# A change to a kernel

A Trainium2 kernel in raw Bass. Each change is traced through the code before it is run; then its result is given, and at the end why.

## The inputs

The reference program's inputs, by name, type and shape:

~~~text
L0_attn_hidden: float32 [1, 1024, 256]
L0_attn_time_maa_x: float32 [1, 1, 256]
L0_attn_time_maa_w: float32 [1, 1, 256]
L0_attn_time_maa_k: float32 [1, 1, 256]
L0_attn_time_maa_v: float32 [1, 1, 256]
L0_attn_time_maa_r: float32 [1, 1, 256]
L0_attn_time_maa_g: float32 [1, 1, 256]
L0_attn_time_maa_w1: float32 [256, 160]
L0_attn_time_maa_w2: float32 [5, 32, 256]
L0_attn_time_decay: float32 [1, 1, 256]
L0_attn_time_decay_w1: float32 [256, 64]
L0_attn_time_decay_w2: float32 [64, 256]
L0_attn_time_faaaa: float32 [4, 64]
L0_attn_W_r: float32 [256, 256]
L0_attn_W_k: float32 [256, 256]
L0_attn_W_v: float32 [256, 256]
L0_attn_W_g: float32 [256, 256]
L0_attn_W_o: float32 [256, 256]
L0_attn_ln_gamma: float32 [256]
L0_attn_ln_beta: float32 [256]
L0_ffn_SU_ug: float32 [256]
L0_ffn_SU_dp: float32 [1024]
L0_ffn_Wscale_ug: float32 [2048]
L0_ffn_Wscale_dp: float32 [256]
L0_ffn_W_up: float32 [1024, 256]
L0_ffn_W_gate: float32 [1024, 256]
L0_ffn_W_down: float32 [256, 1024]
~~~

## The kernel

This version passes the check below. Parts that the changes do not touch are left out, as marked.

~~~python
from contextlib import ExitStack
import concourse.bass as bass
from concourse import mybir
F32 = mybir.dt.float32
F32R = mybir.dt.float32r
U32 = mybir.dt.uint32
ACT = mybir.ActivationFunctionType
ALU = mybir.AluOpType
T = 1024
C = 256
P = 128
CH = C // P
HS = 64
HEADS = C // HS
TG = 256
G = T // TG
Q = 128
J = TG // Q
DMIX = 32
DDEC = 64
INTER = 1024
IT = INTER // P
LEVELS = [1, 2, 4, 8, 16, 32, 64]
HALF = Q // 2
# ... lines 25 to 28 left out
_at = 0
for _name, _n in [("maa_x", CH), ("maa_w", CH), ("maa_k", CH), ("maa_r", CH), ("maa_v", CH), ("maa_g", CH),
                  ("decay", CH), ("u", CH), ("gamma", CH), ("beta", CH), ("su_ug", CH), ("ws_up", IT),
                  ("ws_gate", IT), ("su_dp", IT)]:
# ... lines 33 to 38 stand in the diff
MIX_BANK = {"w": 6, "k": 1, "r": 0, "v": 7, "g": 5}
DEC1_BANK = 6
# ... lines 41 to 43 left out
DIAG_BANK = 0
KT_BANK = 1
OUT_BANK = 2
STATE_BANK = [0, 4]
NT_BANK = 3
WO_BANK = 2
# ... lines 50 to 55 stand in the diff
        eng.wait_ge(sem, value)
def build(nc, d):
    with ExitStack() as ctx:
        def sb(name, shape, dt=F32):
            return ctx.enter_context(nc.sbuf_tensor(name, shape, dt))
        def sem(name):
            return ctx.enter_context(nc.semaphore(name))
        def moment_tiles(name, n):
            return {k: sb(f"{name}_{k}", [P, n]) for k in ("sum", "diff", "m2", "sq", "mean", "var", "m2n")}
        bank = [ctx.enter_context(nc.psum_tensor(f"bank{i}", [P, 512], F32)) for i in range(8)]
        xT = sb("xT", [P, CH, TG + 1])
        xtok = sb("xtok", [P, J, C])
# ... lines 68 to 70 left out
        w2g = sb("w2g", [DMIX, C])
        dw1 = sb("dw1", [P, CH, DDEC])
        dw2 = sb("dw2", [DDEC, C])
# ... lines 74 to 86 stand in the diff
        mixed = sb("mixed", [P, 2, CH, TG])
        xm = {n: sb(f"x_{n}", [P, CH, TG]) for n in MIXES}
        zt = sb("zt", [P, TG])
# ... lines 90 to 93 left out
        kq = sb("kq", [P, CH, TG])
        rq = sb("rq", [P, CH, 2, TG])
        ruk = sb("ruk", [P, CH, TG])
# ... lines 97 to 105 left out
        norm = sb("norm", [P, J, C])
        nT = sb("nT", [P, CH, TG])
        og = sb("og", [P, CH, TG])
        res = sb("res", [P, J, C])
        stat1 = sb("stat1", [P, J, 6])
        m1 = moment_tiles("m1", J)
        rs1 = sb("rs1", [P, J])
        y = sb("y", [P, J, C])
        wsu = sb("wsu", [P, 2 * IT])
        sdu = sb("sdu", [P, IT])
        ya = sb("ya", [P, TG])
        yu = sb("yu", [P, CH, TG])
        xh = [sb(f"xh_{n}", [P, CH, TG], F32R) for n in ("hi", "lo")]
# ... lines 119 to 132 stand in the diff
        xT_loaded = sem("xT_loaded")
        xtok_loaded = sem("xtok_loaded")
# ... lines 135 to 169 left out
        norm_ready = sem("norm_ready")
# ... lines 171 to 173 left out
        wo_psum = sem("wo_psum")
        res_ready = sem("res_ready")
        var1_ready = sem("var1_ready")
        rs1_ready = sem("rs1_ready")
        y_ready = sem("y_ready")
        scales_ready = sem("scales_ready")
        wd_step = sem("wd_step")
        wd_psum = sem("wd_psum")
        wd_ready = sem("wd_ready")
        yT_psum = sem("yT_psum")
        ya_ready = sem("ya_ready")
        yu_ready = sem("yu_ready")
        xh_psum = sem("xh_psum")
# ... lines 187 to 197 stand in the diff
        rs2_ready = sem("rs2_ready")
        out_ready = sem("out_ready")
# ... lines 200 to 208 left out
        def vcol(name, i, lo=0, hi=P):
            return vec[lo:hi, VEC[name] + i:VEC[name] + i + 1]
        now, before = xT[:, :, 1:TG + 1], xT[:, :, 0:TG]
        def flat(t):
            return t[:].rearrange("p c t -> p (c t)")
        def half(b, c):
            return bank[b][:, c * TG:(c + 1) * TG]
        def halves(b):
            return bank[b][:, :].rearrange("p (c t) -> p c t", c=2)
        block = ctx.enter_context(nc.Block())
        @block.sync
        def _(sp):
# ... lines 221 to 241 stand in the diff
                load_xT(g + 2)
# ... lines 243 to 247 left out
            for j in range(J):
                sp.wait_ge(out_ready, G + 1 + j)
                sp.dma_start(d["out"][:, (G - 1) * J + j, :], outs[:, j]).then_inc(stored, 16)
            sp.wait_ge(stored, 16 * (G + J))
        @block.gpsimd
        def _(pool):
            nc.gpsimd.memset(S[:], 0.0).then_inc(S_zeroed, 1)
            nc.gpsimd.memset(xT[:, :, 0:1], 0.0)
            nc.gpsimd.memset(neghalf[:], -0.5)
# ... lines 257 to 263 stand in the diff
                pool.wait_ge(mixed_ready, 5 * g + i + 1)
                wait_last(pool, {"w": dec1_psum, "k": k_psum, "r": r_psum, "v": v_psum, "g": g_psum}[MIXES[i]], g)
                nc.gpsimd.tensor_tensor(xm[MIXES[i]][:], mixed[:, i % 2], now, ALU.add).then_inc(xm_ready, 1)
# ... lines 267 to 277 left out
            def group_rsqrt(g):
                pool.wait_ge(gvar_ready, g + 1)
                wait_last(pool, norm_ready, g)
                nc.gpsimd.tensor_tensor(grs[:], gm["var"][:], neghalf[:], ALU.pow).then_inc(grs_ready, 1)
            def rsqrt1(g):
                pool.wait_ge(var1_ready, g + 1)
                wait_last(pool, y_ready, g)
                nc.gpsimd.tensor_tensor(rs1[:], m1["var"][:], neghalf[:, 0:J], ALU.pow).then_inc(rs1_ready, 1)
            def rsqrt2(r):
# ... lines 287 to 303 stand in the diff
                        for i in range(5):
                            mix_add(g + 1, i)
# ... lines 306 to 316 stand in the diff
        def _(act):
            act.dma_start(vec[:], d["vec"]).then_inc(L["vec"], 16)
# ... lines 319 to 333 stand in the diff
                nc.scalar.activation(zt[:], half(Z_BANK, 0), ACT.Tanh)
                nc.scalar.activation(ztg[:], bank[Z_BANK][0:DMIX, TG:2 * TG], ACT.Tanh).then_inc(z_tanh, 1)
            def decay_tanh(g):
                act.wait_ge(dec1_psum, g + 1)
                wait_last(act, dec2_psum, g)
                nc.scalar.activation(tdec[:], bank[DEC1_BANK][0:DDEC, 0:TG], ACT.Tanh).then_inc(dec1_tanh, 1)
            def k_out(g):
# ... lines 341 to 343 left out
                nc.scalar.copy(kq[:], halves(PROJ_BANK["k"])).then_inc(k_ready, 1)
# ... lines 345 to 354 left out
            def r_out(g):
# ... lines 356 to 358 left out
                for e in range(2):
                    lo, hi = e * HS, (e + 1) * HS
                    last = nc.scalar.copy(rq[lo:hi, :, e], halves(PROJ_BANK["r"])[lo:hi])
                last.then_inc(r_ready, 1)
            def v_out(g):
                act.wait_ge(v_psum, g + 1)
                wait_last(act, st_psum, 2 * g)
                nc.scalar.copy(vs[:], halves(PROJ_BANK["v"])).then_inc(v_ready, 1)
            def g_out(g):
                act.wait_ge(g_psum, g + 1)
                wait_last(act, og_ready, g)
                nc.scalar.activation(gT[:], halves(PROJ_BANK["g"]), ACT.Silu).then_inc(g_ready, 1)
            def bonus_out(g):
                act.wait_ge(bonus_psum, g + 1)
                wait_last(act, diag_written, g)
                nc.scalar.copy(bonus[:], bank[DIAG_BANK][:, 0:J * CH * 2].rearrange("p (a e) -> p a e", e=2)).then_inc(
                    bonus_copied, 1)
            def kT_out(g):
                act.wait_ge(kT_psum, g + 1)
                wait_last(act, st_psum, 2 * g)
                nc.scalar.copy(kT[:], bank[KT_BANK][:].rearrange("p (j c n) -> p j c n", j=J, c=CH)).then_inc(kT_ready, 1)
# ... lines 380 to 386 left out
            def y_signed(r):
                act.wait_ge(yT_psum, r + 1)
                act.wait_ge(yu_ready, r)
                nc.scalar.activation(ya[:], half(FFN_BANK, 0), ACT.Copy, scale=vcol("su_ug", 0)).then_inc(ya_ready, 1)
            def x_rotated(r):
                act.wait_ge(xh_psum, r + 1)
                act.wait_ge(ug_psum, IT * r)
                s = 1.0 / (C ** 0.5 * FFN_SCALE)
                nc.scalar.mul(xh[0][:, 0], half(FFN_BANK, 0), s)
                nc.scalar.mul(xh[0][:, 1], half(FFN_BANK, 1), -s).then_inc(xh_ready, 1)
            def silu(r, it):
                act.wait_ge(ug_psum, IT * r + it + 1)
                act.wait_ge(h_ready, IT * r + max(it - 1, 0))
                nc.scalar.activation(sg[:, it % 2], half(UG_BANK[it % 2], 1), ACT.Silu,
                                     scale=wsu[:, IT + it:IT + it + 1]).then_inc(silu_ready, 1)
# ... lines 402 to 421 stand in the diff
                    v_out(1)
# ... lines 423 to 438 left out
            nc.scalar.activation(zt[:], rq[:, 0, 0], ACT.Tanh).then_inc(tanh_loaded, 1)
# ... lines 440 to 446 stand in the diff
            r_out(0)
            v_out(0)
            g_out(0)
            turn(0, first=True)
            act.wait_ge(scales_ready, 1)
            with act.Fori(1, G - 1) as g:
# ... lines 453 to 460 stand in the diff
                dve.wait_ge(xT_loaded, 16 * g + 16)
                nc.vector.tensor_tensor(xx[:], before, now, ALU.subtract).then_inc(xx_done, 1)
                dve.wait_ge(xx_done, g + 1)
                wait_last(dve, z_psum, g)
                for c in range(CH):
                    last = nc.vector.scalar_tensor_tensor(xxx[:, c], xx[:, c], vcol("maa_x", c), now[:, c],
                                                          ALU.mult, ALU.add)
                last.then_inc(xxx_ready, 1)
            def mix(g, i):
                dve.wait_ge(mix_psum, 5 * g + i + 1)
                wait_last(dve, xm_ready, 5 * g + max(i - 1, 0))
                for c in range(CH):
                    last = nc.vector.scalar_tensor_tensor(mixed[:, i % 2, c], half(MIX_BANK[MIXES[i]], c),
                                                          vcol("maa_" + MIXES[i], c), xx[:, c], ALU.add, ALU.mult)
                last.then_inc(mixed_ready, 1)
# ... lines 476 to 483 left out
            def diagonal(g):
                dve.wait_ge(bonus_copied, g + 1)
# ... lines 486 to 492 stand in the diff
                Ln = LEVELS[n]
                nb = TG // (2 * Ln)
# ... lines 495 to 501 left out
                for e in range(2):
                    lo, hi = e * HS, (e + 1) * HS
# ... lines 504 to 514 left out
                nc.vector.copy_predicated(
# ... lines 516 to 518 left out
                    bank[LEVEL_BANK[n % 2]][:].rearrange("p (a b l) -> p a b l", a=m, l=Ln)).then_inc(A_copied, 1)
            def state(g, j):
# ... lines 521 to 524 left out
                for c in range(CH):
                    for e in range(2):
                        lo, hi = e * HS, (e + 1) * HS
# ... lines 528 to 531 left out
            def moments(g, stat, m, n, eps, parts_done, var_ready):
                nc.vector.tensor_tensor(m["sum"][:], stat[:, :, 1], stat[:, :, 4], ALU.add)
                nc.vector.tensor_tensor(m["diff"][:], stat[:, :, 1], stat[:, :, 4], ALU.subtract)
                nc.vector.tensor_tensor(m["m2"][:], stat[:, :, 2], stat[:, :, 5], ALU.add).then_inc(parts_done, 1)
                dve.wait_ge(parts_done, 2 * g + 1)
                nc.vector.tensor_scalar(m["mean"][:], m["sum"][:], 0.5, None, ALU.mult)
                nc.vector.scalar_tensor_tensor(m["sq"][:], m["diff"][:], 0.25, m["diff"][:], ALU.mult, ALU.mult)
                nc.vector.tensor_scalar(m["m2n"][:], m["m2"][:], 1.0 / n, eps, ALU.mult,
                                        ALU.add).then_inc(parts_done, 1)
                dve.wait_ge(parts_done, 2 * g + 2)
                nc.vector.tensor_tensor(m["var"][:], m["sq"][:], m["m2n"][:], ALU.add).then_inc(var_ready, 1)
# ... lines 543 to 547 left out
            def group_norm(g):
# ... lines 549 to 559 left out
                nc.vector.tensor_tensor(per_head(norm), heads_out, of_head(gm["mean"]), ALU.subtract).then_inc(centred, 1)
            def group_norm_apply(g):
                dve.wait_ge(centred, g + 1)
                dve.wait_ge(grs_ready, g + 1)
                nc.vector.tensor_tensor(per_head(norm), per_head(norm), of_head(grs), ALU.mult).then_inc(norm_ready, 1)
            def gate(g):
                dve.wait_ge(nT_ready, g + 1)
                dve.wait_ge(g_ready, g + 1)
                wait_last(dve, wo_psum, g)
                nc.vector.tensor_tensor(og[:], nT[:], gT[:], ALU.mult).then_inc(og_ready, 1)
            def residual1(g):
                dve.wait_ge(wo_psum, g + 1)
# ... lines 572 to 608 stand in the diff
                dve.wait_ge(ya_ready, r + 1)
                dve.wait_ge(xh_psum, r)
                nc.vector.scalar_tensor_tensor(yu[:, 0], half(FFN_BANK, 1), vcol("su_ug", 1), ya[:], ALU.mult, ALU.add)
                nc.vector.scalar_tensor_tensor(yu[:, 1], half(FFN_BANK, 1), vcol("su_ug", 1), ya[:], ALU.mult,
                                               ALU.subtract).then_inc(yu_ready, 1)
            def x_low(r):
                dve.wait_ge(xh_ready, r + 1)
                dve.wait_ge(ug_psum, IT * r)
                s = 1.0 / (C ** 0.5 * FFN_SCALE)
                for c in range(CH):
                    last = nc.vector.scalar_tensor_tensor(xh[1][:, c], half(FFN_BANK, c), -s if c else s,
                                                          xh[0][:, c].bitcast(F32), ALU.mult, ALU.subtract)
# ... lines 621 to 676 stand in the diff
                else:
# ... lines 678 to 692 stand in the diff
            dve.wait_ge(L["vec"], 16)
            nc.vector.tensor_scalar(wsu[:], vec[:, VEC["ws_up"]:VEC["ws_up"] + 2 * IT], FFN_SCALE, None, ALU.mult)
            nc.vector.tensor_scalar(sdu[:], vec[:, VEC["su_dp"]:VEC["su_dp"] + IT],
                                    1.0 / INTER ** 0.5, None, ALU.mult).then_inc(scales_ready, 1)
            dve.wait_ge(scales_ready, 1)
            dve.wait_ge(zeroed, 1)
# ... lines 699 to 708 stand in the diff
            turn(G - 1, last=True)
            x_low(G)
# ... lines 711 to 718 stand in the diff
                pe.wait_ge(L[name], count)
            def keep_warm(n):
                for _ in range(n):
                    nc.tensor.matmul(bank[LEVEL_BANK[0]][:, 0:C], S[:, 0], flat(S), start=True, stop=True)
            def z(g):
# ... lines 724 to 726 left out
                elif not isinstance(g, int):
                    pe.wait_ge(h_ready, IT * g)
# ... lines 729 to 734 left out
            def mix(g, i, early=False):
                n = MIXES[i]
                f = PART[n]
                if i == 0:
                    pe.wait_ge(z_tanh, g + 1)
                    if early:
                        pe.wait_ge(g_ready, 1)
                elif n == "k" and not early:
                    wait_last(pe, kT_ready, g)
                elif n == "r":
                    if early:
                        pe.wait_ge(bonus_copied, 1)
                    else:
                        wait_last(pe, S_ready, 2 * g)
                elif n == "v":
                    wait_last(pe, res2_ready, g)
                lo, hi = (0, DMIX) if n == "g" else (f * DMIX, (f + 1) * DMIX)
                for c in range(CH):
                    w, zz = (w2g, ztg) if n == "g" else (w2, zt)
                    last = nc.tensor.matmul(half(MIX_BANK[n], c), w[lo:hi, c * P:(c + 1) * P], zz[lo:hi, :], start=True,
                                            stop=True, tile_position=(lo, 0))
                last.then_inc(mix_psum, 1)
            def dec1(g):
                pe.wait_ge(xm_ready, 5 * g + 1)
                for c in range(CH):
                    last = nc.tensor.matmul(bank[DEC1_BANK][0:DDEC, 0:TG], dw1[:, c], xm["w"][:, c], start=c == 0,
                                            stop=c == CH - 1)
                last.then_inc(dec1_psum, 1)
# ... lines 763 to 768 left out
            def channels(g, n, done):
# ... lines 770 to 777 left out
                last.then_inc(done, 1)
# ... lines 779 to 786 left out
            def diagonal(g):
                pe.wait_ge(ruk_ready, g + 1)
# ... lines 789 to 795 stand in the diff
                Ln = LEVELS[n]
# ... lines 797 to 815 left out
            def k_transpose(g, first):
                pe.wait_ge(k_scaled, 7 * g + 7)
                if first:
# ... lines 819 to 834 stand in the diff
                    for e in range(2):
                        nc.tensor.matmul(bank[OUT_BANK][:, at + e * HS:at + (e + 1) * HS], rq[:, c, e, j * Q:(j + 1) * Q],
# ... lines 837 to 849 left out
            def norm_transpose(g):
                pe.wait_ge(norm_ready, g + 1)
# ... lines 852 to 876 stand in the diff
                    pe.wait_ge(wd_ready, IT // 2)
                elif not last:
                    pe.wait_ge(mixed_ready, 5 * r + 4)
                pe.wait_ge(res2_ready, r)
# ... lines 881 to 891 stand in the diff
                    pe.wait_ge(xl_ready, r + 1)
                if it <= 1 and (not isinstance(r, int) or r < G):
                    pe.wait_ge((v_ready, g_ready)[it], r + 1)
                pe.wait_ge(h_ready, IT * r + max(it - 1, 0))
                b = UG_BANK[it % 2]
                for e, w in enumerate((wu, wg)):
                    terms = [(c, wp, xp) for c in range(CH) for wp, xp in ((1, 0), (0, 1), (0, 0))]
                    for n, (c, wp, xp) in enumerate(terms):
# ... lines 900 to 912 stand in the diff
                    rotate_x(g)
                diagonal(g)
                for n in range(7):
# ... lines 916 to 943 stand in the diff
                elif last:
                    down(g, 0, 0, 3)
                    chunk(g, 1, first)
                    down(g, 0, 3)
# ... lines 948 to 954 stand in the diff
                    chunk(g, 1, first)
# ... lines 956 to 970 left out
            pe.wait_ge(S_zeroed, 1)
# ... lines 972 to 978 stand in the diff
            loaded("dw", 32)
            dec1(0)
# ... lines 981 to 985 left out
            loaded("W_v")
# ... lines 987 to 996 stand in the diff
            rotate_x(G)
# ... lines 998 to 1006 stand in the diff
    for n in LEVELS:
        t = np.arange(Q)
        t = t[(t // n) % 2 == 1][None, :]
        parts.append((s // (2 * n) == t // (2 * n)) & ((s // n) % 2 == 0))
    return np.concatenate(parts, axis=1).astype(np.float32)
def _hadamard(np):
    m = np.ones((1, 1), np.float32)
    while m.shape[0] < P:
        m = np.block([[m, m], [m, -m]])
    return m
def kernel(**inputs):
# ... lines 1018 to 1023 left out
    def rows(m):
        return m.reshape(-1, P, m.shape[1]).transpose(1, 0, 2)
# ... lines 1026 to 1031 stand in the diff
    vec += [cols(a[F_ + n]) for n in ("SU_ug", "Wscale_ug", "SU_dp")]
    arrays = {
        "xT": rows(x.T), "xtok": rows(x), "vec": np.concatenate(vec, axis=1),
        "w1": rows(a[A_ + "time_maa_w1"]), "w2": w2[0:4].reshape(P, C), "w2g": w2[4],
# ... lines 1036 to 1043 stand in the diff
    arrays = {k: np.ascontiguousarray(v) for k, v in arrays.items()}
    nc = _bacc.Bacc("TRN2", target_bir_lowering=False, num_devices=1)
# ... lines 1046 to 1052 left out
~~~

## The check

Each version is built for the chip and then run in the instruction-level simulator with its race detector on. The run must end, and the outputs must be finite and agree with the reference within bounds. A version can fail by a data race, a semaphore race, a deadlock, NaN or inf, wrong values, a read of memory that it has not written, or a refusal by the build. The simulator fills memory that was never written with NaN and refuses most reads of bytes that still belong to an earlier tile. The race detector takes semaphore waits and drains, with what follows from them, as order. Queue order serves between TensorE's matmuls and transposes, except in the row-tile case below; on another engine it does not order a compute instruction's write after an earlier compute instruction's read, whatever the distance. It also counts as data races, when nothing orders them, two engines on one PSUM bank and 32-partition quadrant, reads included; two matmuls from different row tiles of one tiling mode into one bank and quadrant; and two Pool instructions in which different Q7 cores both read or both write the same 16 partitions, the cores being counted from each operand's start partition. A wait on an engine's compute instruction covers its earlier compute instructions. Most reads of SBUF or PSUM bytes last written under another tensor's name are refused, padding included.

## Change 1, to the kernel above

~~~diff
--- before.py
+++ after.py
@@ -33,6 +33,12 @@
     VEC[_name] = _at
     _at += _n
 VCOLS = _at
+CONST = {}
+_at = 0
+for _name, _n in [("had", P), ("had_neg", P), ("ident", P), ("heads", 2), ("masks", HALF * len(LEVELS))]:
+    CONST[_name] = (_at, _at + _n)
+    _at += _n
+CCOLS = _at
 PART = {"w": 0, "k": 1, "v": 2, "r": 3, "g": 4}
 MIXES = ["w", "k", "r", "v", "g"]
 Z_BANK = 5
@@ -50,6 +56,7 @@
 UG_BANK = [5, 6]
 WD_BANK = [2, 7]
 FFN_BANK = 7
+HB = 4
 LAST_BANK = [7, 2]
 def wait_last(eng, sem, value):
     if not isinstance(value, int) or value > 0:
@@ -74,13 +81,11 @@
         proj = {n: sb(f"W_{n}", [P, CH, C]) for n in "krvgo"}
         wup = sb("wup", [P, CH, INTER])
         wgate = sb("wgate", [P, CH, INTER])
+        wdownT = sb("wdownT", [P, IT, C])
         wdown = sb("wdown", [P, IT, C])
-        wd_tmp = sb("wd_tmp", [P, IT, C])
         wsrow = sb("wsrow", [P, C])
-        had = sb("had", [P, P])
-        ident = sb("ident", [P, P])
-        heads = sb("heads", [P, 2])
-        masks = sb("masks", [P, HALF * len(LEVELS)])
+        const = sb("const", [P, CCOLS])
+        had, had_neg, ident, heads, masks = (const[:, CONST[n][0]:CONST[n][1]] for n in CONST)
         neghalf = sb("neghalf", [P, J * HEADS])
         xx = sb("xx", [P, CH, TG])
         xxx = sb("xxx", [P, CH, TG])
@@ -119,14 +124,16 @@
         wu = [sb(f"wu_{n}", [P, CH, INTER], F32R) for n in ("hi", "lo")]
         wg = [sb(f"wg_{n}", [P, CH, INTER], F32R) for n in ("hi", "lo")]
         sg = sb("sg", [P, 2, TG])
-        h = sb("h", [P, IT, TG])
+        h = sb("h", [P, HB, TG])
+        hs = [sb(f"h_{n}", [P, IT, TG], F32R) for n in ("hi", "lo")]
+        wd = [sb(f"wd_{n}", [P, IT, C], F32R) for n in ("hi", "lo")]
         res2 = sb("res2", [P, J, C])
         stat2 = sb("stat2", [P, J, 6])
         m2 = moment_tiles("m2", J)
         rs2 = sb("rs2", [P, J])
         outs = sb("outs", [P, J, C])
         L = {n: sem(f"load_{n}") for n in ("vec", "w1", "w2", "dw", "W_k", "W_r", "W_v", "W_g", "W_o", "wup",
-                                          "wgate", "wdown", "wsrow", "const", "heads", "masks")}
+                                          "wgate", "wdown", "wsrow", "const")}
         S_zeroed = sem("S_zeroed")
         zeroed = sem("zeroed")
         tanh_loaded = sem("tanh_loaded")
@@ -187,11 +194,15 @@
         xh_ready = sem("xh_ready")
         xl_ready = sem("xl_ready")
         whi_ready = sem("whi_ready")
+        wd_hi_ready = sem("wd_hi_ready")
+        wd_lo_ready = sem("wd_lo_ready")
         wu_lo_ready = sem("wu_lo_ready")
         wg_lo_ready = sem("wg_lo_ready")
         ug_psum = sem("ug_psum")
         silu_ready = sem("silu_ready")
         h_ready = sem("h_ready")
+        hh_ready = sem("hh_ready")
+        hl_ready = sem("hl_ready")
         dn_psum = sem("dn_psum")
         res2_ready = sem("res2_ready")
         var2_ready = sem("var2_ready")
@@ -221,21 +232,25 @@
             sp.dma_start(now, d["xT"][:, :, 0:TG]).then_inc(xT_loaded, 16)
             sp.dma_start(w1[:], d["w1"]).then_inc(L["w1"], 16)
             sp.dma_start(dw1[:], d["dw1"]).then_inc(L["dw"], 16)
-            sp.dma_start(proj["k"][:], d["W_k"]).then_inc(L["W_k"], 16)
-            sp.dma_start(proj["r"][:], d["W_r"]).then_inc(L["W_r"], 16)
-            sp.dma_start(masks[:], d["masks"]).then_inc(L["masks"], 16)
-            sp.dma_start(xtok[:], d["xtok"][:, 0:J, :]).then_inc(xtok_loaded, 16)
-            sp.dma_start(wup[:], d["wup"]).then_inc(L["wup"], 16)
+            for n in "krvg":
+                sp.dma_start(proj[n][:], d["W_" + n]).then_inc(L["W_" + n], 16)
+            sp.dma_start(wdownT[:], d["wdown"]).then_inc(L["wdown"], 16)
+            sp.dma_start(const[:], d["const"]).then_inc(L["const"], 16)
             def load_xT(g):
                 wait_last(sp, xm_ready, 5 * g)
                 sp.dma_start(xT[:], d["xT"][:, :, bass.ds(g * TG - 1, TG + 1)]).then_inc(xT_loaded, 16)
             def load_xtok(g):
-                wait_last(sp, res_ready, g)
+                wait_last(sp, y_ready, g)
                 sp.dma_start(xtok[:], d["xtok"][:, bass.ds(g * J, J), :]).then_inc(xtok_loaded, 16)
             def store(g):
                 sp.wait_ge(out_ready, g + 2)
                 sp.dma_start(d["out"][:, bass.ds(g * J, J), :], outs[:]).then_inc(stored, 16)
             load_xT(1)
+            sp.dma_start(wsrow[:], d["wsrow"].to_broadcast([P, C])).then_inc(L["wsrow"], 16)
+            sp.dma_start(wup[:], d["wup"]).then_inc(L["wup"], 16)
+            sp.dma_start(wgate[:], d["wgate"]).then_inc(L["wgate"], 16)
+            sp.dma_start(proj["o"][:], d["W_o"]).then_inc(L["W_o"], 16)
+            sp.dma_start(xtok[:], d["xtok"][:, 0:J, :]).then_inc(xtok_loaded, 16)
             load_xtok(1)
             load_xT(2)
             with sp.Fori(1, G - 2) as g:
@@ -257,7 +272,7 @@
             nc.gpsimd.memset(rq[:], 0.0).then_inc(zeroed, 1)
             pool.wait_ge(zeroed, 1)
             for s, n in [(yT_psum, 1), (ya_ready, 1), (yu_ready, 1), (xh_psum, 1), (xh_ready, 1), (xl_ready, 1), (ug_psum, IT),
-                         (silu_ready, IT), (h_ready, IT), (dn_psum, 1), (res2_ready, 1), (var2_ready, 1),
+                         (silu_ready, IT), (h_ready, IT), (hh_ready, IT), (hl_ready, IT), (dn_psum, 1), (res2_ready, 1), (var2_ready, 1),
                          (rs2_ready, 1), (out_ready, 1), (stored, 16)]:
                 pool.sem_inc(s, n)
             def mix_add(g, i):
@@ -287,17 +302,33 @@
                 pool.wait_ge(var2_ready, r + 1)
                 pool.wait_ge(out_ready, r)
                 nc.gpsimd.tensor_tensor(rs2[:], m2["var"][:], neghalf[:, 0:J], ALU.pow).then_inc(rs2_ready, 1)
-            def split_low(parts, w, highs, done):
-                pool.wait_ge(whi_ready, highs)
-                nc.gpsimd.tensor_tensor(parts[1][:], w[:], parts[0][:].bitcast(F32), ALU.subtract).then_inc(done, 1)
+            def split_low(parts, w, high_ready, highs, done, lo=0, hi=None):
+                pool.wait_ge(high_ready, highs)
+                nc.gpsimd.tensor_tensor(parts[1][:, lo:hi], w[:, lo:hi], parts[0][:, lo:hi].bitcast(F32),
+                                        ALU.subtract).then_inc(done, 1)
+            def h_low(r, it):
+                pool.wait_ge(hh_ready, IT * r + it + 1)
+                if it == 0:
+                    pool.wait_ge(dn_psum, r)
+                nc.gpsimd.tensor_tensor(hs[1][:, it], h[:, it % HB], hs[0][:, it].bitcast(F32), ALU.subtract).then_inc(
+                    hl_ready, 1)
             def turn(g, first=False, last=False):
                 for n in range(7):
                     scale_k(g, n)
-                    if first and 1 <= n <= 5:
-                        mix_add(1, n - 1)
+                    if first and n >= 2:
+                        mix_add(1, n - 2)
+                    elif not first and n >= 1:
+                        h_low(g, n - 1)
+                if first:
+                    split_low(wu, wup, whi_ready, 1, wu_lo_ready)
+                    split_low(wd, wdown, wd_hi_ready, 1, wd_lo_ready, 0, 6)
+                else:
+                    h_low(g, 6)
+                    h_low(g, 7)
                 group_rsqrt(g)
                 if first:
-                    split_low(wg, wgate, 2, wg_lo_ready)
+                    split_low(wg, wgate, whi_ready, 2, wg_lo_ready)
+                    split_low(wd, wdown, wd_hi_ready, 2, wd_lo_ready, 6, IT)
                 else:
                     rsqrt2(g)
                     if not last:
@@ -306,11 +337,12 @@
                 rsqrt1(g)
             for i in range(5):
                 mix_add(0, i)
-            split_low(wu, wup, 1, wu_lo_ready)
             turn(0, first=True)
             with pool.Fori(1, G - 1) as g:
                 turn(g)
             turn(G - 1, last=True)
+            for it in range(IT):
+                h_low(G, it)
             for j in range(J):
                 rsqrt2(G + j)
         @block.scalar
@@ -319,15 +351,6 @@
             act.dma_start(w2[:], d["w2"]).then_inc(L["w2"], 16)
             act.dma_start(w2g[:], d["w2g"]).then_inc(L["w2"], 16)
             act.dma_start(dw2[:], d["dw2"]).then_inc(L["dw"], 16)
-            act.dma_start(proj["v"][:], d["W_v"]).then_inc(L["W_v"], 16)
-            act.dma_start(proj["g"][:], d["W_g"]).then_inc(L["W_g"], 16)
-            act.dma_start(had[:], d["had"]).then_inc(L["const"], 16)
-            act.dma_start(ident[:], d["ident"]).then_inc(L["const"], 16)
-            act.dma_start(heads[:], d["heads"]).then_inc(L["heads"], 16)
-            act.dma_start(wdown[:], d["wdown"]).then_inc(L["wdown"], 16)
-            act.dma_start(wsrow[:], d["wsrow"].to_broadcast([P, C])).then_inc(L["wsrow"], 16)
-            act.dma_start(proj["o"][:], d["W_o"]).then_inc(L["W_o"], 16)
-            act.dma_start(wgate[:], d["wgate"]).then_inc(L["wgate"], 16)
             def z(g):
                 act.wait_ge(z_psum, g + 1)
                 wait_last(act, mix_psum, 5 * g)
@@ -402,20 +425,36 @@
             def split_high(name, parts, w):
                 act.wait_ge(L[name], 16)
                 nc.scalar.copy(parts[0][:], w[:]).then_inc(whi_ready, 1)
+            def wd_high(pairs, lo, hi):
+                act.wait_ge(wd_ready, pairs)
+                nc.scalar.copy(wd[0][:, lo:hi], wdown[:, lo:hi]).then_inc(wd_hi_ready, 1)
+            def h_high(r, it):
+                act.wait_ge(h_ready, IT * r + it + 1)
+                if it == 0:
+                    act.wait_ge(dn_psum, r)
+                nc.scalar.copy(hs[0][:, it], h[:, it % HB]).then_inc(hh_ready, 1)
+            def silus(r):
+                for it in range(IT):
+                    silu(r, it)
+                    if it:
+                        h_high(r, it - 1)
+                h_high(r, IT - 1)
             def turn(g, first=False, last=False):
                 if first:
                     bonus_out(0)
                     z(1)
+                    split_high("wup", wu, wup)
                     split_high("wgate", wg, wgate)
                     decay_tanh(1)
                 else:
                     x_rotated(g)
                     bonus_out(g)
-                    for it in range(IT):
-                        silu(g, it)
+                    silus(g)
                 kT_out(g)
                 if first:
+                    wd_high(3, 0, 6)
                     k_out(1)
+                    wd_high(4, 6, IT)
                     affine(0)
                     decay(1)
                     r_out(1)
@@ -440,7 +479,6 @@
             act.wait_ge(L["vec"], 16)
             act.wait_ge(tanh_loaded, 1)
             z(0)
-            split_high("wup", wu, wup)
             decay_tanh(0)
             k_out(0)
             decay(0)
@@ -453,8 +491,7 @@
                 turn(g)
             turn(G - 1, last=True)
             x_rotated(G)
-            for it in range(IT):
-                silu(G, it)
+            silus(G)
         @block.vector
         def _(dve):
             def token_mix(g):
@@ -486,7 +523,7 @@
                 wait_last(dve, o_psum, 2 * g)
                 n = J * CH * 2
                 nc.vector.tensor_tensor(A[:].rearrange("p a e t -> p (a e) t"),
-                                        ident[:].rearrange("p (a t) -> p a t", a=1).to_broadcast([P, n, Q]),
+                                        ident.rearrange("p (a t) -> p a t", a=1).to_broadcast([P, n, Q]),
                                         bonus[:].rearrange("p a (e t) -> p (a e) t", t=1).to_broadcast([P, n, Q]),
                                         ALU.mult).then_inc(diag_written, 1)
             def level(g, n):
@@ -572,37 +609,40 @@
                 wait_last(dve, y_ready, g)
                 dve.wait_ge(xtok_loaded, 16 * g + 16)
                 nc.vector.tensor_tensor(res[:], halves(WO_BANK), xtok[:], ALU.add).then_inc(res_ready, 1)
-                dve.wait_ge(res_ready, g + 1)
+                dve.wait_ge(res_ready, g)
+                moments1(g, res[:])
+            def moments1(g, a):
+                dve.wait_ge(wo_psum, g + 1)
                 for j in range(J):
-                    last = nc.vector.bn_stats(stat1[:, j], res[:, j])
+                    last = nc.vector.bn_stats(stat1[:, j], a[:, j])
                 last.then_inc(stat1_done, 1)
                 dve.wait_ge(stat1_done, g + 1)
                 moments(g, stat1, m1, C, LN_EPS, mv1_done, var1_ready)
-            def norm1(g):
+            def norm1(g, a):
                 dve.wait_ge(rs1_ready, g + 1)
                 dve.wait_ge(yT_psum, g + 1)
                 dve.wait_ge(res2_ready, g + 1)
                 for j in range(J):
-                    last = nc.vector.tensor_scalar(y[:, j], res[:, j], m1["mean"][:, j:j + 1], rs1[:, j:j + 1], ALU.subtract,
+                    last = nc.vector.tensor_scalar(y[:, j], a[:, j], m1["mean"][:, j:j + 1], rs1[:, j:j + 1], ALU.subtract,
                                                    ALU.mult)
                 last.then_inc(y_ready, 1)
-            def rotate_down():
-                dve.wait_ge(L["wdown"], 16)
-                bufs = [wdown, wd_tmp, wdown, wd_tmp]
-                for s, dist in enumerate((4, 2, 1)):
-                    a = bufs[s][:].rearrange("p (b e l) c -> p b e (l c)", e=2, l=dist)
-                    o = bufs[s + 1][:].rearrange("p (b e l) c -> p b e (l c)", e=2, l=dist)
-                    if s:
-                        dve.wait_ge(wd_step, s)
-                    nc.vector.tensor_tensor(o[:, :, 0], a[:, :, 0], a[:, :, 1], ALU.add)
-                    nc.vector.tensor_tensor(o[:, :, 1], a[:, :, 0], a[:, :, 1], ALU.subtract).then_inc(wd_step, 1)
+            def rotate_down(s):
+                a, o = ((wdownT, wdown), (wdown, wdownT))[s]
+                if s == 0:
+                    dve.wait_ge(L["wdown"], 16)
+                else:
+                    dve.wait_ge(wd_step, 1)
+                a, o = (t[:].rearrange("p (b e l) c -> p b e (l c)", e=2, l=2 - s) for t in (a, o))
+                nc.vector.tensor_tensor(o[:, :, 0], a[:, :, 0], a[:, :, 1], ALU.add)
+                nc.vector.tensor_tensor(o[:, :, 1], a[:, :, 0], a[:, :, 1], ALU.subtract).then_inc(wd_step, 1)
             def scale_down(i):
                 if i == 0:
                     dve.wait_ge(L["wsrow"], 16)
+                    dve.wait_ge(wd_step, 2)
                 dve.wait_ge(wd_psum, i + 1)
                 for e in range(2):
                     it = 2 * i + e
-                    last = nc.vector.scalar_tensor_tensor(wdown[:, it], half(WD_BANK[i // 2], e), sdu[:, it:it + 1], wsrow[:],
+                    last = nc.vector.scalar_tensor_tensor(wdown[:, it], half(WD_BANK[i // 3], e), sdu[:, it:it + 1], wsrow[:],
                                                           ALU.mult, ALU.mult)
                 last.then_inc(wd_ready, 1)
             def y_butterfly(r):
@@ -621,56 +661,58 @@
                 last.then_inc(xl_ready, 1)
             def swiglu(r, it):
                 dve.wait_ge(silu_ready, IT * r + it + 1)
-                if it == 0:
-                    dve.wait_ge(dn_psum, r)
-                nc.vector.scalar_tensor_tensor(h[:, it], half(UG_BANK[it % 2], 0), wsu[:, it:it + 1], sg[:, it % 2],
+                dve.wait_ge(hl_ready, IT * r + it + 1 - HB)
+                nc.vector.scalar_tensor_tensor(h[:, it % HB], half(UG_BANK[it % 2], 0), wsu[:, it:it + 1], sg[:, it % 2],
                                                ALU.mult, ALU.mult).then_inc(h_ready, 1)
-            def residual2(r, j0=0, j1=J, b=FFN_BANK):
+            def residual2(r):
                 dve.wait_ge(dn_psum, r + 1)
                 dve.wait_ge(out_ready, r)
-                if not isinstance(r, int) or r <= G:
-                    dve.wait_ge(y_ready, r)
-                nc.vector.tensor_tensor(res2[:, j0:j1], halves(b)[:, j0:j1], y[:, j0:j1], ALU.add).then_inc(res2_ready, 1)
+                dve.wait_ge(y_ready, r)
+                nc.vector.tensor_tensor(res2[:], halves(FFN_BANK), y[:], ALU.add).then_inc(res2_ready, 1)
                 dve.wait_ge(res2_ready, r + 1)
+                moments2(r, res2[:], 0, J)
+            def moments2(r, a, j0, j1):
+                dve.wait_ge(dn_psum, r + 1)
                 for j in range(j0, j1):
-                    last = nc.vector.bn_stats(stat2[:, j], res2[:, j])
+                    last = nc.vector.bn_stats(stat2[:, j], a[:, j])
                 last.then_inc(stat2_done, 1)
                 dve.wait_ge(stat2_done, r)
                 moments(r - 1, stat2, m2, C, LN_EPS, mv2_done, var2_ready)
-            def norm2(r, j0=0, j1=J):
+            def norm2(r, a, j0=0, j1=J):
                 dve.wait_ge(rs2_ready, r + 1)
                 dve.wait_ge(stored, 16 * min(r, G) if isinstance(r, int) else 16 * r)
                 for j in range(j0, j1):
-                    last = nc.vector.tensor_scalar(outs[:, j], res2[:, j], m2["mean"][:, j:j + 1], rs2[:, j:j + 1],
+                    last = nc.vector.tensor_scalar(outs[:, j], a[:, j], m2["mean"][:, j:j + 1], rs2[:, j:j + 1],
                                                    ALU.subtract, ALU.mult)
                 last.then_inc(out_ready, 1)
             def turn(g, first=False, last=False):
-                if first:
-                    token_mix(1)
-                else:
+                if not first:
                     x_low(g)
                 diagonal(g)
                 for n in range(7):
                     level(g, n)
                     if not first:
                         swiglu(g, n)
-                    elif 1 <= n <= 5:
-                        mix(1, n - 1)
-                        if n <= 2:
-                            scale_down(n - 1)
+                        continue
+                    if n == 0:
+                        token_mix(1)
+                    elif n >= 2:
+                        mix(1, n - 2)
+                    if n % 2 == 0 and n <= 4:
+                        scale_down(n // 2)
                 if not first:
                     swiglu(g, 7)
                 state(g, 0)
-                if not first and not last:
+                if first:
+                    scale_down(3)
+                elif not last:
                     token_mix(g + 1)
                 group_norm(g)
                 if not last:
                     state(g, 1)
                 group_norm_apply(g)
                 if first:
-                    scale_down(2)
                     gate(0)
-                    scale_down(3)
                 elif last:
                     gate(g)
                     residual2(g)
@@ -678,15 +720,19 @@
                     residual2(g)
                     mix(g + 1, 0)
                     mix(g + 1, 1)
-                    norm2(g)
+                    norm2(g, res2[:])
                     mix(g + 1, 2)
                     gate(g)
                     mix(g + 1, 3)
                     mix(g + 1, 4)
-                residual1(g)
-                norm1(g)
+                if first or last:
+                    moments1(g, halves(WO_BANK))
+                    norm1(g, halves(WO_BANK))
+                else:
+                    residual1(g)
+                    norm1(g, res[:])
                 if last:
-                    norm2(g)
+                    norm2(g, res2[:])
                 else:
                     r_u_k(g + 1)
                 y_butterfly(g + 1)
@@ -699,10 +745,10 @@
             token_mix(0)
             for i in range(5):
                 mix(0, i)
-            rotate_down()
+            rotate_down(0)
             r_u_k(0)
-            dve.wait_ge(L["const"], 32)
-            dve.wait_ge(L["masks"], 16)
+            rotate_down(1)
+            dve.wait_ge(L["const"], 16)
             turn(0, first=True)
             with dve.Fori(1, G - 1) as g:
                 turn(g)
@@ -711,8 +757,8 @@
             for it in range(IT):
                 swiglu(G, it)
             for j in range(J):
-                residual2(G + j, j, j + 1, LAST_BANK[j])
-                norm2(G + j, j, j + 1)
+                moments2(G + j, halves(LAST_BANK[j]), j, j + 1)
+                norm2(G + j, halves(LAST_BANK[j]), j, j + 1)
         @block.tensor
         def _(pe):
             def loaded(name, count=16):
@@ -789,7 +835,7 @@
                 pe.wait_ge(w_ready, g + 1)
                 for a in range(J * CH):
                     j, c = divmod(a, CH)
-                    last = nc.tensor.matmul(bank[DIAG_BANK][:, 2 * a:2 * a + 2], ruk[:, c, j * Q:(j + 1) * Q], heads[:],
+                    last = nc.tensor.matmul(bank[DIAG_BANK][:, 2 * a:2 * a + 2], ruk[:, c, j * Q:(j + 1) * Q], heads,
                                             start=True, stop=True)
                 last.then_inc(bonus_psum, 1)
             def level(g, n):
@@ -819,16 +865,16 @@
                     pe.wait_ge(mixed_ready, 5 + 2)
                 for a in range(J * CH):
                     j, c = divmod(a, CH)
-                    last = nc.tensor.transpose(bank[KT_BANK][:, a * P:(a + 1) * P], kq[:, c, j * Q:(j + 1) * Q], ident[:])
+                    last = nc.tensor.transpose(bank[KT_BANK][:, a * P:(a + 1) * P], kq[:, c, j * Q:(j + 1) * Q], ident)
                 last.then_inc(kT_psum, 1)
             def chunk(g, j, first):
                 if j == 0:
                     if first:
-                        pe.wait_ge(wd_ready, IT // 4)
+                        pe.wait_ge(wd_ready, 3)
                     pe.wait_ge(A_copied, 7 * g + 7)
                     pe.wait_ge(q_scaled, 7 * g + 7)
                     pe.wait_ge(v_ready, g + 1)
-                    wait_last(pe, res_ready, g)
+                    wait_last(pe, y_ready, g)
                 wait_last(pe, S_ready, 2 * g + j)
                 for c in range(CH):
                     at = j * C + c * P
@@ -852,25 +898,31 @@
                 for c in range(CH):
                     for j in range(J):
                         last = nc.tensor.transpose(bank[NT_BANK][:, c * TG + j * Q:c * TG + (j + 1) * Q],
-                                                   norm[:, j, c * P:(c + 1) * P], ident[:])
+                                                   norm[:, j, c * P:(c + 1) * P], ident)
                 last.then_inc(nT_psum, 1)
-            def w_o(g):
+            def w_o(g, add_x=False):
+                if add_x:
+                    pe.wait_ge(norm_ready, g + 1)
+                    pe.wait_ge(xtok_loaded, 16 * g + 16)
+                    nc.tensor.matmul(bank[WO_BANK][:], ident, flat(xtok), start=True, stop=False)
                 pe.wait_ge(og_ready, g + 1)
                 for j in range(J):
                     for c in range(CH):
                         last = nc.tensor.matmul(half(WO_BANK, j), og[:, c, j * Q:(j + 1) * Q], proj["o"][:, c],
-                                                start=c == 0, stop=c == CH - 1)
+                                                start=c == 0 and not add_x, stop=c == CH - 1)
                 last.then_inc(wo_psum, 1)
             def rotate_down(i):
                 if i == 0:
-                    loaded("const", 32)
-                    pe.wait_ge(wd_step, 3)
+                    pe.wait_ge(wd_step, 2)
                 else:
                     pe.wait_ge(wd_ready, i)
-                if i == 2:
+                if i == 3:
                     pe.wait_ge(mixed_ready, 5 + 4)
-                nc.tensor.matmul(bank[WD_BANK[i // 2]][:], had[:], wd_tmp[:, 2 * i:2 * i + 2].rearrange("p a c -> p (a c)"),
-                                 start=True, stop=True).then_inc(wd_psum, 1)
+                for e, m in enumerate((had, had_neg if i >= 2 else had)):
+                    t = 4 * e + 2 * (i % 2)
+                    last = nc.tensor.matmul(bank[WD_BANK[i // 3]][:], m, wdownT[:, t:t + 2].rearrange("p a c -> p (a c)"),
+                                            start=e == 0, stop=e == 1)
+                last.then_inc(wd_psum, 1)
             def y_transpose(r, first=False, last=False):
                 pe.wait_ge(y_ready, r)
                 if first:
@@ -881,11 +933,11 @@
                 for c in range(CH):
                     for j in range(J):
                         last = nc.tensor.transpose(bank[FFN_BANK][:, c * TG + j * Q:c * TG + (j + 1) * Q],
-                                                   y[:, j, c * P:(c + 1) * P], ident[:])
+                                                   y[:, j, c * P:(c + 1) * P], ident)
                 last.then_inc(yT_psum, 1)
             def rotate_x(r):
                 pe.wait_ge(yu_ready, r + 1)
-                nc.tensor.matmul(bank[FFN_BANK][:], had[:], yu[:].rearrange("p c t -> p (c t)"), start=True,
+                nc.tensor.matmul(bank[FFN_BANK][:], had, yu[:].rearrange("p c t -> p (c t)"), start=True,
                                  stop=True).then_inc(xh_psum, 1)
             def up_gate(r, it):
                 if it == 0:
@@ -900,13 +952,17 @@
                         last = nc.tensor.matmul(half(b, e), w[wp][:, c, it * P:(it + 1) * P], xh[xp][:, c], start=n == 0,
                                                 stop=n == len(terms) - 1)
                 last.then_inc(ug_psum, 1)
-            def down(r, j, first=0, end=IT, b=FFN_BANK, done=J - 1):
-                if j == 0 and first == 0:
-                    pe.wait_ge(h_ready, IT * r + IT)
+            def down(r, j, first=0, end=IT, b=FFN_BANK, add_y=False):
+                if add_y:
+                    nc.tensor.matmul(half(b, j), ident, y[:, j], start=True, stop=False)
                 for it in range(first, end):
-                    last = nc.tensor.matmul(half(b, j), h[:, it, j * Q:(j + 1) * Q], wdown[:, it], start=it == 0,
-                                            stop=it == IT - 1)
-                if j >= done and end == IT:
+                    if j == 0:
+                        pe.wait_ge(hl_ready, IT * r + it + 1)
+                    for hp, wp in ((1, 0), (0, 1), (0, 0)):
+                        last = nc.tensor.matmul(half(b, j), hs[hp][:, it, j * Q:(j + 1) * Q], wd[wp][:, it],
+                                                start=it == 0 and hp == 1 and not add_y,
+                                                stop=it == IT - 1 and hp == wp == 0)
+                if end == IT and (j == J - 1 or add_y):
                     last.then_inc(dn_psum, 1)
             def turn(g, first=False, last=False):
                 if not first:
@@ -916,28 +972,27 @@
                     level(g, n)
                     if not first:
                         up_gate(g, n)
-                    elif n == 0:
+                        continue
+                    if n == 1:
                         z(1)
-                    elif n <= 5:
-                        mix(1, n - 1, early=True)
-                        if n <= 2:
-                            rotate_down(n - 1)
-                    else:
-                        dec1(1)
+                    elif n >= 2:
+                        mix(1, n - 2, early=True)
+                    if n % 2 == 0 and n <= 4:
+                        rotate_down(n // 2)
                 k_transpose(g, first)
                 if not first:
                     up_gate(g, 7)
                 chunk(g, 0, first)
                 if first:
+                    dec1(1)
+                    rotate_down(3)
                     chunk(0, 1, first)
                     channels(1, "k", k_psum)
                     dec2(1)
-                    rotate_down(2)
                     norm_transpose(0)
-                    rotate_down(3)
                     channels(1, "r", r_psum)
                     loaded("W_o")
-                    w_o(0)
+                    w_o(0, add_x=True)
                     v(1)
                     channels(1, "g", g_psum)
                     y_transpose(1, first=True)
@@ -948,7 +1003,7 @@
                     down(g, 1, 0, 5)
                     norm_transpose(g)
                     down(g, 1, 5)
-                    w_o(g)
+                    w_o(g, add_x=True)
                     y_transpose(G, last=True)
                 else:
                     down(g, 0)
@@ -972,7 +1027,7 @@
             keep_warm(5)
             loaded("w1")
             z(0)
-            keep_warm(4)
+            keep_warm(2)
             loaded("w2", 32)
             for i in range(5):
                 mix(0, i)
@@ -987,10 +1042,11 @@
             v(0)
             loaded("W_g")
             channels(0, "g", g_psum)
-            loaded("heads")
+            loaded("const")
             turn(0, first=True)
             pe.wait_ge(wu_lo_ready, 1)
             pe.wait_ge(wg_lo_ready, 1)
+            pe.wait_ge(wd_lo_ready, 2)
             with pe.Fori(1, G - 1) as g:
                 turn(g)
             turn(G - 1, last=True)
@@ -998,9 +1054,7 @@
             for it in range(IT):
                 up_gate(G, it)
             for j in range(J):
-                if j == 1:
-                    pe.wait_ge(res_ready, G)
-                down(G, j, b=LAST_BANK[j], done=0)
+                down(G, j, b=LAST_BANK[j], add_y=True)
 def _masks(np):
     s = np.arange(Q)[:, None]
     parts = []
@@ -1026,6 +1080,7 @@
     def cols(v):
         return v.reshape(-1, P).T
     x = a[A_ + "hidden"][0]
+    had = _hadamard(np)
     w2 = a[A_ + "time_maa_w2"]
     vec = [cols(a[A_ + "time_maa_" + n]) for n in "xwkrvg"]
     vec += [cols(a[A_ + n]) for n in ("time_decay", "time_faaaa", "ln_gamma", "ln_beta")]
@@ -1036,8 +1091,8 @@
         "dw1": rows(a[A_ + "time_decay_w1"]), "dw2": a[A_ + "time_decay_w2"],
         "wup": rows(a[F_ + "W_up"].T), "wgate": rows(a[F_ + "W_gate"].T), "wdown": rows(a[F_ + "W_down"].T),
         "wsrow": a[F_ + "Wscale_dp"].reshape(1, C),
-        "had": _hadamard(np), "ident": np.eye(P, dtype=np.float32), "masks": _masks(np),
-        "heads": np.kron(np.eye(2, dtype=np.float32), np.ones((HS, 1), np.float32)),
+        "const": np.concatenate([had, -had, np.eye(P, dtype=np.float32),
+                                 np.kron(np.eye(2, dtype=np.float32), np.ones((HS, 1), np.float32)), _masks(np)], axis=1),
     }
     for n in "krvgo":
         arrays["W_" + n] = rows(a[A_ + "W_" + n].T)
~~~

### Trace

**Step 1. Inventory, in diff order.**
- Constants: a `CONST` table packs had, had_neg, ident, heads and masks into `const`, 3·128+2+448 = 834 columns. `HB = 4` is new.
- Buffers: `wdownT` and `had_neg` are added and `wd_tmp` is removed. `h` shrinks to 4 slots. `hs` and `wd` (hi/lo, F32R) are new.
- Semaphores: `wd_hi_ready`, `wd_lo_ready`, `hh_ready` and `hl_ready` are new. The heads and masks load semaphores go.
- SP: the loads are gathered here, and `load_xtok` now waits on `y_ready`.
- Pool: seeds for hh/hl, a ranged `split_low`, new `h_low`, first-turn `mix_add` moved one level later, and `split_low(wu)` moved into the turn.
- ACT: loads removed. `split_high("wup")` moves into turn 0. `wd_high`, `h_high` and `silus` are new.
- DVE: two-step `rotate_down`, `WD_BANK[i // 3]`, `swiglu` on `h[:, it % HB]`, `moments1`/`moments2` able to read PSUM, and a changed first turn.
- PE: `w_o` and `down` can add x or y through ident. `down` has three terms, `rotate_down` sums two matmuls, and the first turn moves `z(1)`, the mixes, `rotate_down` and `dec1(1)`.
- Host: one `const` array.

**Step 2. Constants and space.** The host concatenates had, -had, eye, kron and masks, widths 128, 128, 128, 2 and 448, in `CONST` order. Growth per partition: wdownT replaces wd_tmp, h is -4 KiB, hs +16 KiB, wd +16 KiB and had_neg +512 B, about +28.5 KiB net. The total cannot be formed because several allocations are left out. The visible large tensors do not by themselves reach the 208 KiB or so that the Trainium skill's SBUF page gives as usable.

**Step 3. Down weights.** DVE step 0 reads wdownT and writes wdown with l=2, so pairs are at distance 2. Step 1 waits `wd_step` 1 and writes wdownT with l=1. The distance-4 stage moves to PE: i=0 sums tiles 0,1 with 4,5; i=1 sums 2,3 with 6,7; i=2,3 subtract through had_neg. The output tiles 2i, 2i+1 agree with `it = 2 * i + e`. `scale_down(0)` waits `wd_step` 2 before it overwrites wdown, and step 1 has read wdown by then. Banks for i=0..3 are 2,2,2,7. Bank 2 is released to `chunk` by `wd_ready` 3, and before i=3 uses bank 7 `pe.wait_ge(mixed_ready, 5 + 4)` covers the v mix, the fourth one.

**Step 4. Does the four-slot `h` get overwritten early?** For r=1, it=0, `swiglu` waits `hl_ready` 8+1-4 = 5, and the seed is 8. For it=4 it waits 9, which is `h_low(1,0)`. At r=1, it=7 it waits 12, `h_low(1,3)`; at r=2, it=0 it waits 13, `h_low(1,4)`, the last user of slot 0. `h_low` itself waits on hh, so the ACT reader is covered too. `hs` is released by `dn_psum >= r`, and `down` waits `hl_ready` for every tile at j=0. Slots hold.

**Step 5. Middle turns: can Pool block the levels?** Pool runs `scale_k(g,n)` before `h_low(g,n-1)`. That needs `h_high(n-1)`, queued after `silu(n)`, which needs `up_gate(g,n)`, after PE `level(g,n)`. The body of `level` is left out, but the level-n scale already precedes this wait, so nothing printed closes a cycle.

**Step 6. The first turn, ACT against PE.** ACT in turn 0 runs:
`bonus_out(0)`, `z(1)`, two `split_high`, `decay_tanh(1)`, then `kT_out(g)`.
`decay_tanh(1)` holds `act.wait_ge(dec1_psum, g + 1)`, that is dec1_psum >= 2. `dec1(0)` gives 1. The second increment comes only from PE `dec1(1)`.

Before the change, PE issued `dec1(1)` at n == 6, ahead of `k_transpose`. Now PE runs levels 0..6, `k_transpose(0)`, `chunk(0, 0, first)`, and only then `dec1(1)`.

Question: does `chunk(0,0)` need anything that ACT produces after `decay_tanh(1)`? `kT_out(0)` makes `kT` and increments `kT_ready`. Its own guard `wait_last(act, st_psum, 2 * g)` shows that the state matmuls are the readers of `kT`, two st_psum counts per group.

**Step 7. Where is the state matmul for j=0?** The tail of `chunk` is left out, so its place must come from printed lines. `chunk(0,1)` opens with `wait_last(pe, S_ready, 2 * g + j)`, which is S_ready >= 1. That count belongs to DVE `state(0,0)`, which updates the state from the j=0 product. PE must have issued that product before this wait. Between `k_transpose` and `chunk(0,1)` the PE stream has only `chunk(0,0)`, `dec1(1)` and `rotate_down(3)`. The bodies of `k_transpose`, `dec1` and `rotate_down` show no state matmul, so it stands in `chunk(0,0)`. It reads `kT`, so it has to wait for `kT_ready` 1.

**Step 8. Following the cycle with values.**
- PE in `chunk(0,0)` waits kT_ready >= 1; the value is 0.
- ACT has not reached `kT_out(0)`; it waits dec1_psum >= 2; the value is 1.
- `dec1(1)` is behind `chunk(0,0)` on PE.

Could another engine break it? `kT_ready` is produced in ACT's `kT_out`, and dec1_psum in PE's `dec1`. The seed list has neither. Pool's `mix_add(1,0)` can run and supply xm_ready 6, but that only enables `dec1(1)`; it does not issue it. The Trainium skill's big-picture page gives each engine its own instruction stream, so a wait at the head of ACT's stream keeps `kT_out` back.

**Step 9. Remaining places.** `w_o(add_x=True)` opens the whole of bank 2 with start=True over 512 columns and then accumulates with start=False; `norm_ready` covers DVE's reads of the output there. The `add_y` seed likewise precedes the three-term sum. `h_low` keeps off PSUM, as GpSimd requires. At turn 0 `wd_high(3, 0, 6)` needs `scale_down(2)`, issued by DVE at n=4 before any state wait; it would complete. None of these is met before the stall.

**Step 10. Weighing.** The cycle in steps 6 to 8 is independent of timing and occurs in the first group. The exact `kT_ready` wait is unseen, yet both the S_ready wait and the sole producer of `kT` force the dependence. The expected result is that PE and ACT stop in turn 0, and the other engines then pile up behind them.

Verdict before the run: it deadlocks (chance of passing: 4 in 100).

### Result

The version deadlocked.

~~~text
DeadlockException: Deadlock detected!
simulate(): machine quiescent with 10 timeline(s) still parked — deadlock:
  Core 0: PE waits for ACT, ACT waits for PE.
  The program has branches, so an instruction said to be still to come may never run.
  Core 0: PE is stuck at I-1584 (EventSemaphore, just before kernel.py:893): kT_ready (Sem148) is 0 and must be >= 1. ACT I-426 (TensorCopy, kernel.py:402) would add 1, but comes 2 instructions after I-423, where ACT is stuck; 2 more instructions would add to it.
  Core 0: ACT is stuck at I-423 (EventSemaphore, just before kernel.py:362): dec1_psum (Sem125) is 1 and must be >= 2. PE I-1589 (Matmult, kernel.py:806) would add 1, but comes 4 instructions after I-1584, where PE is stuck; 1 more instruction would add to it.
  Core 0: DVE is stuck at I-826 (EventSemaphore, just before kernel.py:565): st_psum (Sem150) is 0 and must be >= 1. PE I-1586 (Matmult, kernel.py:893) would add 1, but comes 2 instructions after I-1584, where PE is stuck; 5 more instructions would add to it.
  Core 0: SP is stuck at I-69 (DMACopy, kernel.py:244): y_ready (Sem162) is 0 and must be >= 1. DVE I-886 (TensorScalarPtr, kernel.py:626) would add 1, but comes 44 instructions after I
~~~

## Why change 1 failed

Another version passed the same check. Against the failing version:

~~~diff
--- before.py
+++ after.py
@@ -445,13 +445,13 @@
                     z(1)
                     split_high("wup", wu, wup)
                     split_high("wgate", wg, wgate)
-                    decay_tanh(1)
                 else:
                     x_rotated(g)
                     bonus_out(g)
                     silus(g)
                 kT_out(g)
                 if first:
+                    decay_tanh(1)
                     wd_high(3, 0, 6)
                     k_out(1)
                     wd_high(4, 6, IT)
@@ -909,7 +909,8 @@
                 for j in range(J):
                     for c in range(CH):
                         last = nc.tensor.matmul(half(WO_BANK, j), og[:, c, j * Q:(j + 1) * Q], proj["o"][:, c],
-                                                start=c == 0 and not add_x, stop=c == CH - 1)
+                                                start=c == 0 and not add_x,
+                                                stop=c == CH - 1 and (j == J - 1 or not add_x))
                 last.then_inc(wo_psum, 1)
             def rotate_down(i):
                 if i == 0:
~~~

The message's cycle has two edges. On ACT, the first turn runs `decay_tanh(1)` before `kT_out(g)`, and `decay_tanh` opens with `act.wait_ge(dec1_psum, g + 1)`, so it needs 2 while `dec1(0)` has given 1. The second increment comes from PE's `dec1(1)`. The change moved that call from level 6, ahead of `k_transpose`, to after `chunk(g, 0, first)`. PE stands in that chunk at I-1584 with kT_ready 0, needing 1, and ACT would supply it at I-426, behind its own block at I-423. Each engine waits for an increment queued behind the other's wait. DVE (st_psum) and SP (y_ready) only pile up behind.

In the kernel before the change the same ACT order was safe because `dec1(1)` was issued at n == 6, before anything that needed `kT`.

The deciding rule comes from the code and message: an increment that sits behind a blocked wait in the same stream does not come until that wait is met. The skill's big-picture page gives each engine its own instruction stream.

The repair's first hunk moves `decay_tanh(1)` below `kT_out(g)`. `kT_ready` then no longer depends on `dec1(1)`, which cures the cycle. The second hunk changes only the `stop` flag of the matmuls in `w_o`; it touches no semaphore and has no part in this deadlock. A chip would be harmed too: the two waits can never be satisfied, and the skill's page on hangs names unsatisfiable waits as a cause (not run).

The trace in hindsight. The forecast was right, and for the real cause. Step 6 decided it by comparing the new place of `dec1(1)` with `decay_tanh(1)` ahead of `kT_out(g)`; step 8 closed the cycle with the values the message prints, kT_ready 0 of 1 and dec1_psum 1 of 2. Step 7 rested on left-out lines: it inferred the state matmul and its `kT_ready` wait inside `chunk(0,0)`. The message settles that, with PE stuck on kT_ready at I-1584 and the st_psum increment following at I-1586. Step 5 also leaned on the unprinted body of `level`, and the deadlock does not test it. No second fault was named.

To carry over. When a call that signals another engine is moved later past a wait, list what that other engine queues behind its wait for the signal, and check that nothing the moved call now follows depends on it, the unrolled first turn included.
